# A change to a kernel

A Trainium2 kernel in raw Bass. Each change is traced through the code before it is run; then its result is given, and at the end why.

## The inputs

From the reference program:

~~~python
kernel_name = 'mk_decoder_preln_d2_seqx_r8_ea1fd4'
~~~

The reference program's inputs, by name, type and shape:

~~~text
x: float32 [16, 64, 256]
ctx_2048: float32 [16, 64, 256]
mask_BxSxS2_ff0: float32 [16, 64, 64]
L0_attn_Wq: float32 [256, 256]
L0_attn_Wk: float32 [256, 256]
L0_attn_Wv: float32 [256, 256]
L0_attn_Wo: float32 [256, 256]
L0_xattn_gamma: float32 []
L0_ffn_w_gate: float32 [256, 1024]
L0_ffn_w_up: float32 [256, 1024]
L0_ffn_w_down: float32 [1024, 256]
L1_attn_Wq: float32 [256, 256]
L1_attn_bq: float32 [256]
L1_attn_Wk: float32 [256, 256]
L1_attn_bk: float32 [256]
L1_attn_Wv: float32 [256, 256]
L1_attn_bv: float32 [256]
L1_attn_Wo: float32 [256, 256]
L1_attn_bo: float32 [256]
L1_xattn_wq: float32 [256, 256]
L1_xattn_bq: float32 [256]
L1_xattn_wk: float32 [256, 256]
L1_xattn_bk: float32 [256]
L1_xattn_wv: float32 [256, 256]
L1_xattn_bv: float32 [256]
L1_xattn_wo: float32 [256, 256]
L1_xattn_bo: float32 [256]
L1_ffn_router_w: float32 [16, 256]
L1_ffn_e_bias: float32 [16]
L1_ffn_gate_up_proj: float32 [16, 192, 256]
L1_ffn_down_proj: float32 [16, 256, 96]
L1_ffn_shared_gate_w: float32 [96, 256]
L1_ffn_shared_up_w: float32 [96, 256]
L1_ffn_shared_down_w: float32 [256, 96]
~~~

## The kernel

This version passes the check below. Parts that the changes do not touch are left out, as marked.

~~~python
import numpy as np
import concourse.bass as bass
from concourse import mybir
from contextlib import ExitStack
F32 = mybir.dt.float32
BF16 = mybir.dt.bfloat16
U32 = mybir.dt.uint32
ALU = mybir.AluOpType
ACT = mybir.ActivationFunctionType
AX = mybir.AxisListType
P = 128
B, S, D = 16, 64, 256
TILES = B * S // P
KC = D // P
H, HD = 16, 16
# ... lines 16 to 20 left out
XH, XD = 8, 8
XP = P // XD
XG = 2
XV = 32
# ... lines 25 to 28 left out
PL = 4
GB = I0 // (PL * P)
# ... lines 31 to 33 left out
def constants():
    pos = np.arange(S, dtype=np.float32)
    inv = (1.0 / np.float32(10000.0) ** (np.arange(0, HD, 2, dtype=np.float32) / np.float32(HD))).astype(np.float32)
    ang = np.outer(pos, inv).astype(np.float32)
    cos, sin = np.cos(ang).astype(np.float32), np.sin(ang).astype(np.float32)
    cs = np.stack([cos, cos], -1).reshape(S, HD)
    sn = np.stack([-sin, sin], -1).reshape(S, HD)
    causal = np.where(np.tril(np.ones((S, S), bool)), 0.0, NEG).astype(np.float32)
    head = np.arange(P) // HD
    unit = np.arange(MC * P) // EI
    row, token, pair = np.arange(P)[:, None], np.arange(4 * XD)[None, :], np.arange(4)[None, :]
    place = (row // XV == token // XD) & (row % XV == token % XD)
    total = (row // XV == pair) & (row % XV == XD)
    return {
        "c_ident": np.eye(P, dtype=np.float32),
        "c_rope": np.tile(np.concatenate([cs, sn], 1), (2, 1)).astype(np.float32),
        "c_causal": np.tile(causal, (2, 1)),
        "c_parity": np.stack([head % 2 == 0, head % 2 == 1], 1).astype(np.float32),
        "c_place": np.concatenate([place, total], 1).astype(np.float32),
        "c_iota": np.tile(np.arange(E, dtype=np.float32), (P, 1)),
        "c_expert": np.tile(unit[None, :] == np.arange(E)[:, None], (3, 1)).astype("bfloat16"),
    }
class Kit:
    pass
def allocate(nc, ctx, dram):
    k = Kit()
    k.nc, k.dram = nc, dram
    def sb(name, shape, dt=F32):
        return ctx.enter_context(nc.sbuf_tensor(name, shape, dt))
    k.layer_sems = {}
    def sem(name):
        handle = nc.alloc_semaphore(name=name)
        k.layer_sems.setdefault(name.split("_")[0], []).append(handle)
# ... lines 67 to 69 left out
    k.ctx = sb("ctx", [P, TILES, D])
# ... lines 71 to 78 left out
    k.psum = ctx.enter_context(nc.psum_tensor("psum", [P, 8, 512], F32))
# ... lines 80 to 96 left out
    k.on = [sb(f"on{s}", [P, D]) for s in range(2)]
# ... lines 98 to 106 left out
    k.mask = sb("mask", [P, TILES, S])
    k.gamma = sb("gamma", [P, 1])
# ... lines 109 to 111 left out
    k.vT = [k.pT[s][:, :, :].rearrange("p a n -> p (a n)").rearrange("p (c a d) -> p c a d", c=KC, d=XV) for s in range(2)]
    k.xout = [k.qk[s][:, :] for s in range(2)]
    k.place = sb("place", [P, XC])
    k.xrs = sb("xrs", [P, KC, 4, 4, 1])
    k.negmax = sb("negmax", [P, 2 * XP])
    k.mpart = [sb(f"mpart{s}", [P, P // XP, XP], BF16) for s in range(2)]
# ... lines 118 to 130 left out
    both = region_b[:, 0:operands].bitcast(BF16).rearrange("p (o s a n) -> p o s a n", o=2, s=2, a=XP)
    k.qop, k.kop = [both[:, 0, s] for s in range(2)], [both[:, 1, s] for s in range(2)]
# ... lines 133 to 137 left out
    k.w_ffn = {"gate": region_c[:, 0:KC * I0].rearrange("p (k n) -> p k n", k=KC),
               "up": region_c[:, KC * I0:2 * KC * I0].rearrange("p (k n) -> p k n", k=KC),
               "down": region_c[:, 2 * KC * I0:3 * KC * I0].rearrange("p (g i n) -> p g i n", g=GB, i=PL)}
# ... lines 141 to 151 left out
def wait(eng, sem, value):
    if isinstance(value, int) and value <= 0:
        return
    eng.wait_ge(sem, value)
# ... lines 156 to 158 left out
class Steps:
    def __init__(self, eng, sem, t, per):
        self.eng, self.sem, self.t, self.per, self.n = eng, sem, t, per, 0
    def __call__(self, ins):
        self.n += 1
        ins.then_inc(self.sem, 1)
        self.eng.wait_ge(self.sem, self.t * self.per + self.n)
# ... lines 166 to 179 left out
def norm_rstd(k, nc, pool, t, s, stats_ready, rstd_ready):
    pool.wait_ge(stats_ready, t + 1)
    nc.gpsimd.tensor_tensor(k.rstd[:, s, :], k.varplus[:, s, :], k.halfpow[:, :], ALU.pow).then_inc(rstd_ready, 1)
def transpose_weights(k, name, groups, ready=None):
# ... lines 184 to 187 left out
    with nc.Block() as block:
        @block.tensor
        def _(pe):
            if ready is not None:
                pe.wait_ge(*ready)
            for g, (blocks, dst) in enumerate(groups):
                if g >= 4:
                    pe.wait_ge(copied[g % 2], (g - 4) // 2 + 1)
                for j, b in enumerate(blocks):
                    rows, cols = b.shape
                    last = nc.tensor.transpose(k.psum[0:cols, g % 4, j * P:j * P + rows], b, k.ident[0:rows, 0:rows])
                last.then_inc(turned, 1)
# ... lines 200 to 205 left out
        def _(act):
            for g in range(0, len(groups), 2):
                act.wait_ge(turned, g + 1)
                dst, src = out_of(g)
                nc.scalar.activation(dst, src, ACT.Copy).then_inc(by_act, 1)
        @block.vector
        def _(dve):
            for g in range(1, len(groups), 2):
                dve.wait_ge(turned, g + 1)
                dst, src = out_of(g)
                nc.vector.tensor_copy(dst, src).then_inc(by_dve, 1)
def square_groups(raw, dst):
    return [([raw[:, j, kc * P:(kc + 1) * P] for j in range(KC)],
             dst[:, kc, :].rearrange("p (j n) -> p j n", n=P)) for kc in range(KC)]
ROPE, SELF, CROSS = "rope", "self", "cross"
def pipeline4(eng, iteration):
    def stages(i):
        return [i - d if 0 <= i - d < TILES else None for d in range(4)]
    for i in range(4):
        iteration(*stages(i), i % 2)
    with eng.Fori(0, TILES // 2 - 2) as i:
        for j in range(2):
# ... lines 228 to 234 stand in the diff
             "scores_done softmax_in exp_done pT_turned pT_ready v_ready pv_done on_ready oT_turned oT_ready y_done "
             "x_done norm_steps q_steps back_steps last_steps ctx_ready ctxT_ready").split()
    m = {n: sem(f"{name}_{n}") for n in names}
    (stats_ready, rstd_ready, xn_ready, xT_turned, xnT_ready, qk_done, v_done, q_ready, qkT_turned, qT_ready, kTm_ready,
     scores_done, softmax_in, exp_done, pT_turned, pT_ready, v_ready, pv_done, on_ready, oT_turned, oT_ready, y_done,
     x_done, norm_steps, q_steps, back_steps, last_steps, ctx_ready, ctxT_ready) = (m[n] for n in names)
    SC = k.psum[:, 0:4, :]
    TB, QK, VB, OB = (k.psum[:, b, :] for b in range(4, 8))
    xnT = k.xqT if bf else k.xnT
    scale = 1.0 if bf else 0.25
    norm_per = {ROPE: 2, SELF: 2, CROSS: 7}[kind]
# ... lines 246 to 257 stand in the diff
                pe.wait_ge(xnT_ready, t + 1)
                if kind != SELF:
                    wait(pe, q_ready, t)
                if kind != ROPE:
                    wait(pe, kTm_ready, t)
                if kind == ROPE:
                    for kc in range(KC):
                        last = nc.tensor.matmul(QK, xnT[s][:, kc, :], w["qk"][:, kc, :], start=kc == 0, stop=kc == KC - 1)
                elif kind == SELF:
# ... lines 267 to 275 left out
                if kind == CROSS:
# ... lines 277 to 281 left out
                src = k.ctxT[s] if kind == CROSS else xnT[s]
# ... lines 283 to 367 left out
        def _(act):
            def masked_k(t, s, srcs):
                for c, src in enumerate(srcs):
                    for par in range(2):
                        ins = nc.scalar.activation(k.kTm[s][:, c, par, :], src, ACT.Identity, bias=w["bkm"][:, par, c:c + 1], scale=k.parity[:, par:par + 1])
                ins.then_inc(kTm_ready, 1)
            def values(t, s):
                act.wait_ge(v_done, t + 1)
                wait(act, pv_done, t - 1)
                for par in range(2):
                    for b in range(2):
                        ins = nc.scalar.activation(k.vblk[s][64 * par:64 * par + 64, b, :, 16 * par:16 * par + 16],
                                                   VB[64 * b:64 * b + 64, 0:D].rearrange("k (p c d) -> k p c d", c=2, d=HD)[:, :, par, :],
                                                   ACT.Copy)
                ins.then_inc(v_ready, 1)
            def turned_qk(t, s):
# ... lines 384 to 386 left out
                nc.scalar.activation(k.qkT[s][:, 0:2, :], turned[:, 0:2, :], ACT.Copy, scale=1.0 if kind == ROPE else 0.25).then_inc(qT_ready, 1)
                if kind == ROPE:
                    for par in range(2):
                        ins = nc.scalar.activation(k.kTm[s][:, :, par, :], turned[:, 2:4, :], ACT.Copy, scale=k.parity[:, par:par + 1])
                    ins.then_inc(kTm_ready, 1)
            def products(t, s):
                if kind == SELF:
                    act.wait_ge(qk_done, t + 1)
                    wait(act, scores_done, t - 1)
                    for c in range(2):
                        ins = nc.scalar.activation(k.qkT[s][:, c, :], QK[:, c * P:(c + 1) * P], ACT.Identity, bias=w["bq"][:, c:c + 1])
                    ins.then_inc(qT_ready, 1)
# ... lines 399 to 411 left out
            def turned_probs(t, s):
                act.wait_ge(pT_turned, t + 1)
                wait(act, pv_done, t - 1)
                for hh in range(2):
                    c = s * 256 + hh * P
                    ins = nc.scalar.activation(k.pT[s][:, 4 * hh:4 * hh + 4, :], SC[:, :, c:c + P], ACT.Copy)
                ins.then_inc(pT_ready, 1)
# ... lines 419 to 427 left out
            def iteration(tn, tf, tb, tl, s):
                if tn is not None and kind == CROSS:
                    wait(act, xT_turned, tn - 1)
                    nc.scalar.activation(k.ctxs[s][:, :], k.ctx[:, tn, :], ACT.Copy).then_inc(ctx_ready, 1)
# ... lines 432 to 446 left out
        def _(dve):
# ... lines 448 to 463 left out
            def normalise(t, s, own):
                dve.wait_ge(rstd_ready, t + 1)
                wait(dve, xT_turned, t - 1)
                ins = nc.vector.tensor_scalar(k.xn[s][:, :], k.x[:, t, :], k.moments[:, s, 0:1], k.rstd[:, s, :],
                                              ALU.subtract, ALU.mult)
                if kind == CROSS:
                    own(ins)
                    ins = quantise(own, k.xn[s][:, :], k.sx[:, s, :], k.qscr)
                ins.then_inc(xn_ready, 1)
# ... lines 473 to 492 left out
            def divide(t, s):
# ... lines 494 to 498 left out
                ins = nc.vector.tensor_tensor(k.on[s][:, :].rearrange("p (a c d) -> p a c d", c=2, d=HD),
                                              ov[:, :, 0:32].rearrange("p a (c d) -> p a c d", d=HD),
                                              k.rsum[:, s, :, :].unsqueeze(3).broadcast_to([P, PAIRS, 2, HD]), ALU.mult)
                if kind != ROPE:
                    back(ins)
                    ins = nc.vector.tensor_tensor(k.on[s][:, :], k.on[s][:, :], w["bv"][:, :], ALU.add)
                if kind == CROSS:
                    back(ins)
                    ins = quantise(back, k.on[s][:, :], k.so[:, s, :], k.qscr)
                ins.then_inc(on_ready, 1)
                back.end()
            def add_out(t, s):
# ... lines 511 to 513 left out
                if kind == CROSS:
                    own(nc.vector.scalar_tensor_tensor(k.ytmp[:, :], y, k.so[:, s, :], w["swo"][:, :], ALU.mult, ALU.mult))
                    y = k.ytmp[:, :]
                if kind != ROPE:
# ... lines 518 to 521 left out
            def iteration(tn, tf, tb, tl, s):
# ... lines 523 to 527 left out
                if tf is not None and kind != SELF:
                    finish_q(tf, 1 - s)
                if tn is not None:
                    normalise(tn, s, norm)
                if tl is not None:
                    add_out(tl, 1 - s)
# ... lines 534 to 541 stand in the diff
        step(2 * i + 3, 2 * i + 2, 2 * i + 1, 1)
        step(2 * i + 4, 2 * i + 3, 2 * i + 2, 0)
# ... lines 544 to 549 stand in the diff
    names = ("stats_ready rstd_ready src_ready highs_ready rests_ready mids_ready lows_ready written0 written1 first_loaded0 first_loaded1 last_loaded0 last_loaded1 ctx_turned v_ready "
             "s_done max_ready negmax_parts mt_turned mrow_ready first_rows_in last_rows_in st_done exp_done pv_done xout_ready placed on_ready oT_turned x_done "
             "front_steps part_steps back_steps context_ready ones_set sync_waits").split()
    (stats_ready, rstd_ready, src_ready, highs_ready, rests_ready, mids_ready, lows_ready, written0, written1, first_loaded0, first_loaded1, last_loaded0, last_loaded1, ctx_turned, v_ready,
     s_done, max_ready, negmax_parts, mt_turned, mrow_ready, first_rows_in, last_rows_in, st_done, exp_done, pv_done, xout_ready, placed, on_ready, oT_turned, x_done,
     front_steps, part_steps, back_steps, context_ready, ones_set, sync_waits) = (sem("c0_" + n) for n in names)
# ... lines 556 to 566 left out
    SCALE = float(1.0 / np.sqrt(np.float32(XD)))
    scratch = [[nc.dram_tensor(f"scratch_{o}{s}", (3 * XD, XP, D), BF16).ap() for s in range(2)] for o in "qk"]
    operand = [k.qop, k.kop]
    with nc.Block() as block:
        @block.sync
        def _(sp):
# ... lines 573 to 575 left out
            def write(t, s):
                for j, part_ready in enumerate((highs_ready, mids_ready, lows_ready)):
                    hold(part_ready, t + 1)
                    for o in range(2):
                        rows = slice(j * XD, (j + 1) * XD) if o == 0 else slice(j, 3 * XD, 3)
                        sp.dma_start(scratch[o][s][rows, :, :].rearrange("d a n -> a d n"), k.xpart[s][:, j, o, :]).then_inc(written[s], 16)
            def read(t, s, half):
                hold(written[s], nth(t, s, 96))
                cut = slice(half * HP, (half + 1) * HP)
                for o in range(2):
                    src = scratch[o][s].rearrange("r a n -> r (a n)")[:, half * HP * D:(half + 1) * HP * D].unsqueeze(1 - o)
                    src = src.broadcast_to([3 * XD, 3, HP * D] if o == 0 else [3, 3 * XD, HP * D])
# ... lines 588 to 592 left out
            def step(tp, tf, tb, a):
                if tb is not None:
                    rows(tb, a, 1)
                if tp is not None:
# ... lines 597 to 604 stand in the diff
                if tp is not None:
                    if tb is not None:
                        hold(st_done, GR * tb + GR)
                    read(tp, a, 1)
            pipeline3(sp, step)
        @block.gpsimd
        def _(pool):
            def split_max(t, half):
# ... lines 613 to 617 left out
                own(nc.gpsimd.tensor_tensor(k.mpart[half][:, 0, :], src, zero, ALU.add))
                own(nc.gpsimd.tensor_tensor(src, src, k.mpart[half][:, 0, :], ALU.subtract))
                own(nc.gpsimd.tensor_tensor(k.mpart[half][:, 1, :], src, zero, ALU.add))
                nc.gpsimd.tensor_tensor(k.mpart[half][:, 2, :], src, k.mpart[half][:, 1, :], ALU.subtract).then_inc(negmax_parts, 1)
                own.end()
            def context(t, s):
                wait(pool, lows_ready, t - 1)
                wait(pool, ctx_turned, t - 1)
                nc.gpsimd.tensor_tensor(k.xsrc[s][:, 1, :], k.ctx[:, t, :], k.zero[:, :].broadcast_to([P, D]), ALU.add).then_inc(context_ready, 1)
            def step(tp, tf, tb, a):
                if tp is not None:
                    norm_rstd(k, nc, pool, tp, a, stats_ready, rstd_ready)
# ... lines 630 to 640 left out
        def _(pe):
            def turn_max(t, half):
# ... lines 643 to 648 left out
                nc.tensor.transpose(MT[:, :], k.mpart[half][:, :, :].rearrange("p j m -> p (j m)"), k.identb[:, :]).then_inc(mt_turned, 1)
# ... lines 650 to 682 left out
            def step(tp, tf, tb, a):
                before = tb - 1 if tb is not None and not (isinstance(tb, int) and tb == 0) else None
                for g in range(GR):
                    if tb is not None:
# ... lines 687 to 692 left out
                        for j in range(XG):
                            for lc in range(KC):
                                last = nc.tensor.matmul(ST[g % 2][:, j, lc * D:(lc + 1) * D], k.kop[a][0:XR + 3, XG * g + j, lc * P:(lc + 1) * P],
                                                        k.qop[a][0:XR + 3, XG * g + j, :], start=True, stop=True)
                        last.then_inc(st_done, 1)
                    if tf is not None:
                        if g % (GR // 2) == 0:
                            pe.wait_ge(loaded[g // (GR // 2)][1 - a], nth(tf, 1 - a, 32))
                        for j in range(XG):
                            p = XG * g + j
                            wait(pe, max_ready, XP * tf + p - 1)
                            for qc in range(KC):
                                last = nc.tensor.matmul(SB[p % 2][:, qc, :], k.qop[1 - a][0:XR, p, qc * P:(qc + 1) * P],
                                                        k.kop[1 - a][0:XR, p, :], start=True, stop=True)
# ... lines 707 to 714 left out
                    if before is not None and g == 3:
                        turn_out(before)
                    if tb is not None and g >= 1:
# ... lines 718 to 723 stand in the diff
            turn_out(TILES - 1)
        @block.scalar
        def _(act):
# ... lines 727 to 730 left out
            def turned_values(t, s):
                act.wait_ge(ctx_turned, t + 1)
                wait(act, pv_done, GR * (t - 1))
                nc.scalar.activation(k.vT[s][:, :, :, 0:XD], TB[:, D:2 * D].rearrange("p (c a d) -> p c a d", c=KC, d=XD), ACT.Copy).then_inc(v_ready, 1)
# ... lines 735 to 738 left out
            def step(tp, tf, tb, a):
# ... lines 740 to 762 left out
                    half_out(tb, 1)
            pipeline3(act, step)
# ... lines 765 to 776 stand in the diff
                nc.vector.tensor_scalar(k.xsrc[s][:, 0, :], k.x[:, t, :], k.moments[:, s, 0:1], k.rstd[:, s, :],
                                        ALU.subtract, ALU.mult).then_inc(src_ready, 1)
            def add_out(t):
                dve.wait_ge(oT_turned, t + 1)
                nc.vector.tensor_tensor(k.x[:, t, :], k.x[:, t, :], TB[:, 0:D], ALU.add).then_inc(x_done, 1)
            def divide(t):
                dve.wait_ge(placed, t + 1)
                tv = TB[:, 0:KC * 4 * XC].rearrange("p (q b c) -> p q b c", q=KC, b=4)
                nc.vector.reciprocal(k.xrs[:, :, :, :, 0], tv[:, :, :, 4 * XD:]).then_inc(back_steps, 1)
                dve.wait_ge(back_steps, t + 1)
                for qc in range(KC):
                    ins = nc.vector.tensor_tensor(k.on[0][:, qc * P:(qc + 1) * P].rearrange("p (b a d) -> p b a d", b=4, d=XD),
                                                  tv[:, qc, :, 0:4 * XD].rearrange("p b (a d) -> p b a d", d=XD),
                                                  k.xrs[:, qc, :, :, :].broadcast_to([P, 4, 4, XD]), ALU.mult)
                ins.then_inc(on_ready, 1)
            def step(tp, tf, tb, a):
# ... lines 793 to 806 left out
                            divide(before)
                        if before is not None and p == 4 * XG - 1:
                            add_out(before)
# ... lines 810 to 816 stand in the diff
    nc, sem = k.nc, k.sem
    names = ("stats_ready rstd_ready xn_ready xT_turned xnT_ready gate_done up_done silu_ready prod_ready abs_ready kept_ready "
             "down_done x_done front_steps unit_steps").split()
    (stats_ready, rstd_ready, xn_ready, xT_turned, xnT_ready, gate_done, up_done, silu_ready, prod_ready, abs_ready, kept_ready,
     down_done, x_done, front_steps, unit_steps) = (sem("f0_" + n) for n in names)
    G = [k.psum[:, g, :] for g in range(GB)]
    U = [k.psum[:, 2 + g, :] for g in range(GB)]
    TB, Y = k.psum[:, 4, :], k.psum[:, 5, 0:D]
    hid = [k.ffn_h[g][:, :, :] for g in range(GB)]
    mag = [k.ffn_a[g][:, :, :] for g in range(GB)]
    flat = [k.ffn_h[g][:, :, :].rearrange("p i n -> p (i n)") for g in range(GB)]
    with nc.Block() as block:
        @block.gpsimd
        def _(pool):
            def tile(tf, sf, tb, sb):
                if tf is not None:
                    norm_rstd(k, nc, pool, tf, sf, stats_ready, rstd_ready)
            pipeline(pool, tile)
        @block.tensor
        def _(pe):
            def gate_up(t, s, g):
                wait(pe, silu_ready, 2 * t + g - 1)
                for bank, wt, done in ((G[g], w["gate"], gate_done), (U[g], w["up"], up_done)):
                    if wt is w["up"]:
                        wait(pe, prod_ready, 2 * t + g - 1)
                    for i in range(PL):
# ... lines 843 to 846 left out
            def down(t, g):
# ... lines 848 to 851 left out
                    last = nc.tensor.matmul(Y, k.ffn_h[g][:, i, :], w["down"][:, g, i, :], start=g == 0 and i == 0, stop=g == GB - 1 and i == PL - 1)
                last.then_inc(down_done, 1)
            def tile(tf, sf, tb, sb):
                if tb is not None:
                    if isinstance(tb, int) and tb == 0:
                        pe.wait_ge(k.ffn_in, 3 * 16)
# ... lines 858 to 873 left out
        def _(act):
            def unit(t, g):
                u = 2 * t + g
                act.wait_ge(gate_done, u + 1)
                wait(act, prod_ready, u - 1)
                nc.scalar.activation(k.ffn_s[g][:, :], G[g], ACT.Silu).then_inc(silu_ready, 1)
            def magnitude(t, g):
                u = 2 * t + g
                act.wait_ge(prod_ready, u + 1)
                wait(act, kept_ready, u - 1)
                nc.scalar.activation(mag[g], hid[g], ACT.Abs).then_inc(abs_ready, 1)
            def tile(tf, sf, tb, sb):
                if tf is not None:
                    act.wait_ge(xT_turned, tf + 1)
                    wait(act, up_done, 2 * tf - 2)
                    nc.scalar.activation(k.xnT[sf][:, :, :], TB[:, 0:D].rearrange("p (k n) -> p k n", n=P), ACT.Copy).then_inc(xnT_ready, 1)
            def whole(tf, sf, tb, sb):
                if tb is not None:
                    unit(tb, 0)
                    magnitude(tb, 0)
                tile(tf, sf, tb, sb)
                if tb is not None:
                    unit(tb, 1)
                    magnitude(tb, 1)
            pipeline(act, whole)
        @block.vector
        def _(dve):
# ... lines 901 to 926 left out
            def tile(tf, sf, tb, sb):
                if tf is not None:
                    front = Steps(dve, front_steps, tf, 2)
                    norm_moments(k, nc, front, tf, sf, stats_ready)
                    dve.wait_ge(rstd_ready, tf + 1)
# ... lines 932 to 940 left out
            add_out(TILES - 1)
def expert_weights(k):
# ... lines 943 to 951 left out
    for c in range(0, MC, 2):
        groups.append(([k.raw_d[:, nb, (c + j) * P:(c + j + 1) * P] for j in range(2) for nb in range(2)],
                       k.wd[:, c:c + 2, :].rearrange("p c (b n) -> p (c b) n", n=P)))
# ... lines 955 to 965 stand in the diff
    (stats_ready, rstd_ready, xn_ready, xT_turned, xnT_ready, xall_ready, logits_done, front_steps) = (sem("m0_" + n) for n in names)
    TB, LB = k.psum[:, 4, :], k.psum[:, 5, 0:TILES * E]
    with nc.Block() as block:
        @block.gpsimd
        def _(pool):
            def tile(tf, sf, tb, sb):
                if tf is not None:
                    norm_rstd(k, nc, pool, tf, sf, stats_ready, rstd_ready)
            pipeline(pool, tile)
        @block.tensor
        def _(pe):
            def tile(tf, sf, tb, sb):
                if tf is not None:
                    pe.wait_ge(xn_ready, tf + 1)
                    wait(pe, xnT_ready, tf)
                    for kc in range(KC):
                        last = nc.tensor.transpose(TB[:, kc * P:(kc + 1) * P], k.xn[sf][:, kc * P:(kc + 1) * P], k.ident[:, :])
                    last.then_inc(xT_turned, 1)
                if tb is not None:
                    pe.wait_ge(xnT_ready, tb + 1)
                    for kc in range(KC):
                        last = nc.tensor.matmul(LB[:, bass.ds(tb * E, E)], k.xnT[sb][:, kc, :], k.wr[:, kc, :],
                                                start=kc == 0, stop=kc == KC - 1)
                    last.then_inc(logits_done, 1)
            pipeline(pe, tile)
        @block.scalar
        def _(act):
            def tile(tf, sf, tb, sb):
                if tf is not None:
                    act.wait_ge(xT_turned, tf + 1)
                    wait(act, logits_done, tf - 1)
                    wait(act, xall_ready, tf - 1)
                    nc.scalar.activation(k.xnT[sf][:, :, :], TB[:, 0:D].rearrange("p (k n) -> p k n", n=P), ACT.Copy).then_inc(xnT_ready, 1)
            pipeline(act, tile)
        @block.vector
        def _(dve):
            def tile(tf, sf, tb, sb):
                if tf is not None:
                    front = Steps(dve, front_steps, tf, 2)
                    norm_moments(k, nc, front, tf, sf, stats_ready)
                    dve.wait_ge(rstd_ready, tf + 1)
                    wait(dve, xT_turned, tf - 1)
                    nc.vector.tensor_scalar(k.xn[sf][:, :], k.x[:, tf, :], k.moments[:, sf, 0:1], k.rstd[:, sf, :],
                                            ALU.subtract, ALU.mult).then_inc(xn_ready, 1)
                if tb is not None:
                    dve.wait_ge(xnT_ready, tb + 1)
                    nc.vector.tensor_scalar(k.xall[:, :, tb, :], k.xnT[sb][:, :, :], 1.0, None, ALU.mult).then_inc(xall_ready, 1)
            pipeline(dve, tile)
# ... lines 1014 to 1017 left out
    U = [k.psum[:, 2 + g, :] for g in range(2)]
# ... lines 1019 to 1022 left out
    with nc.Block() as block:
        @block.tensor
        def _(pe):
            def half(v):
                for c in range(MCS):
                    n, g = rows[c], c % 2
                    units = v * MCS + c
                    cols = slice(c * P, c * P + n)
                    xs = k.xall[:, :, :, :].rearrange("p k t n -> p k (t n)")
                    wait(pe, silu_ready, units - 1)
                    for kc in range(KC):
                        last = nc.tensor.matmul(G[g][0:n, :], k.wgu[:, kc, 0, cols], xs[:, kc, bass.ds(v * tok, tok)], start=kc == 0, stop=kc == KC - 1)
                    last.then_inc(gate_done, 1)
                    wait(pe, hid_ready, units - 1)
                    for kc in range(KC):
                        last = nc.tensor.matmul(U[g][0:n, :], k.wgu[:, kc, 1, cols], xs[:, kc, bass.ds(v * tok, tok)], start=kc == 0, stop=kc == KC - 1)
                    last.then_inc(up_done, 1)
                    if c < MC:
                        nc.tensor.matmul(C[g], k.expert[:, cols], k.combT[:, bass.ds(v * tok, tok)], start=True, stop=True).then_inc(comb_done, 1)
                for j in range(HALF):
                    pe.wait_ge(hid_ready, v * MCS + MCS)
                    wait(pe, x_done, v * HALF + j - 1)
                    for c in range(MCS):
                        last = nc.tensor.matmul(Y[j % 2], k.hid[0:rows[c], c, j * P:(j + 1) * P], k.wd[0:rows[c], c, :], start=c == 0, stop=c == MCS - 1)
                    last.then_inc(down_done, 1)
            for v in range(TILES // HALF):
                half(v)
        @block.scalar
        def _(act):
            def half(v):
                for c in range(MCS):
                    n, g = rows[c], c % 2
                    units = v * MCS + c
                    act.wait_ge(gate_done, units + 1)
                    wait(act, prod_done, units - 1)
                    nc.scalar.activation(k.sg[g][0:n, :], G[g][0:n, :], ACT.Silu).then_inc(silu_ready, 1)
            for v in range(TILES // HALF):
                half(v)
        @block.vector
        def _(dve):
            def half(v):
                for c in range(MCS):
                    n, g = rows[c], c % 2
                    units = v * MCS + c
                    dve.wait_ge(silu_ready, units + 1)
                    dve.wait_ge(up_done, units + 1)
                    wait(dve, down_done, v * HALF)
                    ins = nc.vector.tensor_tensor(k.hid[0:n, c, :], k.sg[g][0:n, :], U[g][0:n, :], ALU.mult).then_inc(prod_done, 1)
                    dve.wait_ge(prod_done, units + 1)
                    if c < MC:
                        dve.wait_ge(comb_done, v * MC + c + 1)
                        nc.vector.tensor_tensor(k.hid[:, c, :], k.hid[:, c, :], C[g], ALU.mult).then_inc(hid_ready, 1)
                    else:
                        nc.vector.memset(k.pause[:, :], 0.0).then_inc(hid_ready, 1)
                for j in range(HALF):
                    t = v * HALF + j
                    dve.wait_ge(down_done, t + 1)
                    nc.vector.tensor_tensor(k.x[:, t, :], k.x[:, t, :], Y[j % 2], ALU.add).then_inc(x_done, 1)
            for v in range(TILES // HALF):
                half(v)
        @block.sync
        def _(sp):
            for t in range(TILES):
                sp.wait_ge(x_done, t + 1)
                sp.dma_start(tiles_of(out)[:, t, :], k.x[:, t, :]).then_inc(stored, 16)
            sp.wait_ge(stored, TILES * 16)
def route(k):
# ... lines 1090 to 1092 left out
    with nc.Block() as block:
        @block.scalar
        def _(act):
            nc.scalar.activation(k.score[:, :], LB, ACT.Sigmoid).then_inc(scored, 1)
        @block.vector
        def _(dve):
# ... lines 1099 to 1103 left out
            for t in range(TILES):
                ins = nc.vector.max(k.best[:, t, :], pick[:, t, :])
            own(ins)
            for t in range(TILES):
                ins = nc.vector.max_index(k.besti[:, t, :], k.best[:, t, :], pick[:, t, :])
# ... lines 1109 to 1130 left out
        def _(pe):
            pe.wait_ge(parted, 2)
            for t in range(TILES):
                last = nc.tensor.transpose(CB[:, t * P:(t + 1) * P], k.parts[:, t, :, :].rearrange("p s e -> p (s e)"), k.identb[:, :])
            last.then_inc(turned, 1)
def tiles_of(ap):
    return ap.rearrange("b s n -> (b s) n").rearrange("(t p) n -> p t n", p=P)
def rows_of(ap):
    return ap.rearrange("(j p) n -> p j n", p=P)
ATT_RAW = ("L0_attn_Wq", "L0_attn_Wk", "L0_attn_Wv", "L0_attn_Wo", "L1_attn_Wq", "L1_attn_Wk", "L1_attn_Wv", "L1_attn_Wo",
           "L1_xattn_wq", "L1_xattn_wk", "L1_xattn_wv", "L1_xattn_wo")
def load_experts(k, sp):
    d, loads = k.dram, 0
    for u in range(2):
        for f in range(4):
            i = 0
            while i < EI:
                row = EI * f + i
                n = min(EI - i, P - row % P)
                src = d["L1_ffn_gate_up_proj"][:, u * EI + i:u * EI + i + n, :].rearrange("(g f) i n -> f i g n", f=4)[f]
                sp.dma_start(k.raw_gu[row % P:row % P + n, u, row // P:MC:3, :], src).then_inc(k.moe_in, 16)
                loads += 1
                i += n
    for u, n in enumerate(("L1_ffn_shared_gate_w", "L1_ffn_shared_up_w")):
        sp.dma_start(k.raw_gu[0:EI, u, MC, :], d[n]).then_inc(k.moe_in, 16)
    for nb in range(KC):
        sp.dma_start(k.raw_d[:, nb, 0:MC * P].rearrange("p (e i) -> p e i", i=EI),
                     d["L1_ffn_down_proj"][:, nb * P:(nb + 1) * P, :].rearrange("e p i -> p e i")).then_inc(k.moe_in, 16)
    sp.dma_start(k.raw_d[:, :, MC * P:], rows_of(d["L1_ffn_shared_down_w"])).then_inc(k.moe_in, 16)
    sp.dma_start(k.raw_r[:, :], d["L1_ffn_router_w"]).then_inc(k.moe_in, 16)
# ... lines 1161 to 1167 stand in the diff
    k.raw.update({n: k.raw_att[:, i] for i, n in enumerate(ATT_RAW[4:])})
    k.w1_bqk, k.w1_bv, k.w1_bo = k.sb("w1_bqk", [P, 4]), k.sb("w1_bv", [P, D]), k.sb("w1_bo", [P, D])
    k.w2_bq, k.w2_bk, k.w2_bv, k.w2_bo = k.sb("w2_bq", [P, D]), k.sb("w2_bk", [P, 2]), k.sb("w2_bv", [P, D]), k.sb("w2_bo", [P, D])
    k.bias_in, k.ffn_in, k.moe_in = k.sem("bias_in"), k.sem("ffn_in"), k.sem("moe_in")
    k.first_in, k.ctx_in, k.att_in, k.made = k.sem("first_in"), k.sem("ctx_in"), k.sem("att_in"), k.sem("made")
    with nc.Block() as block:
        @block.sync
        def _(sp):
            for n in ATT_RAW[0:4]:
                sp.dma_start(k.raw[n][:, :, :], rows_of(d[n])).then_inc(k.first_in, 16)
            sp.dma_start(k.ident[:, :], d["c_ident"]).then_inc(k.first_in, 16)
            sp.dma_start(k.x[:, :, :], tiles_of(d["x"])).then_inc(k.first_in, 16)
# ... lines 1180 to 1202 stand in the diff
            nc.vector.memset(k.zero[:, :], 0.0)
            nc.vector.memset(k.ones[:, :], 1.0)
            nc.vector.memset(k.unround[:, :], -ROUND)
            for s in range(2):
                ins = nc.vector.memset(k.vblk[s][:, :, :, :], 0.0)
            ins.then_inc(k.made, 1)
            dve.wait_ge(k.made, 1)
            for s in range(2):
                nc.vector.memset(k.vblk[s][0:64, :, :, 32:33], 1.0)
# ... lines 1212 to 1217 stand in the diff
    with nc.Block() as block:
        @block.vector
        def _(dve):
            dve.wait_ge(k.att_in, 8 * 16)
            own = Steps(dve, steps_done, 0, 7)
            for i, raw in enumerate(raws):
                nc.vector.tensor_reduce(k.wabs[:, 2 * i:2 * i + 2], raw[:, :, :], AX.X, ALU.max, apply_absolute_value=True)
            for by, bk in ((k.w1_bkm, k.w1_bqk[:, 2:4]), (k.w2_bkm, k.w2_bk[:, :])):
# ... lines 1226 to 1231 left out
            for first, last, op0, op1 in ((None, ROUND, ALU.mult, ALU.add), (ROUND, 127.0, ALU.subtract, ALU.min), (-127.0, None, ALU.max, None)):
                for i, raw in enumerate(raws):
                    for j in range(KC):
                        row = raw[:, j, :]
                        by = k.wabs[:, 2 * i + j:2 * i + j + 1] if first is None else first
                        ins = nc.vector.tensor_scalar(row, row, by, last, op0, *([op1] if op1 else []))
                own(ins)
            for i in range(n):
                ins = nc.vector.tensor_scalar(k.diag[:, i, :], k.ident[:, :], k.wscale[:, i:i + 1], None, ALU.mult)
            ins.then_inc(diag_ready, 1)
            dve.wait_ge(spread_done, 1)
            for i, scale in enumerate(scales):
                ins = nc.vector.tensor_copy(scale[:, :], k.psum[:, i, 0:D])
# ... lines 1245 to 1247 left out
        def _(pe):
            pe.wait_ge(diag_ready, 1)
            for i in range(2 * len(raws)):
                last = nc.tensor.matmul(k.psum[:, i // 2, (i % 2) * P:(i % 2 + 1) * P], k.ones[:, :], k.diag[:, i, :], start=True, stop=True)
            last.then_inc(spread_done, 1)
def attention_weights(k, w0):
    nc, d, raw, sb = k.nc, k.dram, k.raw, k.sb
    k.w1_bkm, k.w2_bkm = sb("w1_bkm", [P, 2, 2]), sb("w2_bkm", [P, 2, 2])
    w1 = {"qk": w0["qk"], "v": w0["v"], "o": w0["o"], "bq": k.w1_bqk[:, 0:2], "bkm": k.w1_bkm, "bv": k.w1_bv, "bo": k.w1_bo}
    w2 = {"q": sb("w2_q", [P, KC, D], BF16), "k": sb("w2_k", [P, KC, D]), "v": sb("w2_v", [P, KC, D]), "o": sb("w2_o", [P, KC, D], BF16),
          "swq": sb("w2_swq", [P, D]), "swo": sb("w2_swo", [P, D]), "bq": k.w2_bq, "bkm": k.w2_bkm, "bv": k.w2_bv, "bo": k.w2_bo}
    k.wabs, k.wscale, k.diag = sb("wabs", [P, 4]), sb("wscale", [P, 4]), sb("diag", [P, 4, P])
    quantise_weights(k, [raw["L1_xattn_wq"], raw["L1_xattn_wo"]], [w2["swq"], w2["swo"]])
    groups = []
    for n, dst in (("L1_attn_Wq", w1["qk"][:, :, 0:D]), ("L1_attn_Wk", w1["qk"][:, :, D:2 * D]), ("L1_attn_Wv", w1["v"]), ("L1_attn_Wo", w1["o"]),
                   ("L1_xattn_wq", w2["q"]), ("L1_xattn_wk", w2["k"]), ("L1_xattn_wv", w2["v"]), ("L1_xattn_wo", w2["o"])):
        groups += square_groups(raw[n], dst)
    transpose_weights(k, "w1", groups)
    return w1, w2
def decoder(nc, dram, out, layers="012345"):
    ctx = ExitStack()
    with ctx:
        k = allocate(nc, ctx, dram)
        setup(k)
        w0 = {"qk": k.sb("w0_qk", [P, KC, 2 * D]), "v": k.sb("w0_v", [P, KC, D]), "o": k.sb("w0_o", [P, KC, D])}
        raw = k.raw
# ... lines 1274 to 1280 stand in the diff
            sparse_ffn(k, k.w_ffn)
# ... lines 1282 to 1290 stand in the diff
LAYERS = "012345"
_INS = ['x', 'ctx_2048', 'mask_BxSxS2_ff0', 'L0_attn_Wq', 'L0_attn_Wk', 'L0_attn_Wv', 'L0_attn_Wo', 'L0_xattn_gamma',
        'L0_ffn_w_gate', 'L0_ffn_w_up', 'L0_ffn_w_down', 'L1_attn_Wq', 'L1_attn_bq', 'L1_attn_Wk', 'L1_attn_bk',
        'L1_attn_Wv', 'L1_attn_bv', 'L1_attn_Wo', 'L1_attn_bo', 'L1_xattn_wq', 'L1_xattn_bq', 'L1_xattn_wk',
        'L1_xattn_bk', 'L1_xattn_wv', 'L1_xattn_bv', 'L1_xattn_wo', 'L1_xattn_bo', 'L1_ffn_router_w', 'L1_ffn_e_bias',
        'L1_ffn_gate_up_proj', 'L1_ffn_down_proj', 'L1_ffn_shared_gate_w', 'L1_ffn_shared_up_w', 'L1_ffn_shared_down_w']
def kernel(**inputs):
# ... lines 1298 to 1300 left out
    arrays, dram = {}, {}
    for name, a in {**{n: inputs[n] for n in _INS}, **constants()}.items():
        a = np.ascontiguousarray(a)
        arrays[name + "_dram"] = a
        dram[name] = nc.dram_tensor(name + "_dram", a.shape, mybir.dt.from_np(a.dtype), kind="ExternalInput").ap()
    out = nc.dram_tensor("out_dram", (B, S, D), F32, kind="ExternalOutput").ap()
    decoder(nc, dram, out, LAYERS)
    return run(nc, [arrays], core_ids=[0]).results[0]["out_dram"]
~~~

## The check

Each version is built for the chip and then run in the instruction-level simulator with its race detector on. The run must end, and the outputs must be finite and agree with the reference within bounds. A version can fail by a data race, a semaphore race, a deadlock, NaN or inf, wrong values, a read of memory that it has not written, or a refusal by the build. The simulator fills memory that was never written with NaN and refuses most reads of bytes that still belong to an earlier tile.

## Change 1, to the kernel above

~~~diff
--- before.py
+++ after.py
@@ -228,7 +228,7 @@
             iteration(*(2 * i + (4 + j - d) for d in range(4)), j)
     for i in range(TILES, TILES + 3):
         iteration(*stages(i), i % 2)
-def attention(k, name, kind, w):
+def attention(k, name, kind, w, load=None, fill=None):
     nc, sem = k.nc, k.sem
     bf = kind == CROSS
     names = ("stats_ready rstd_ready xn_ready xT_turned xnT_ready qk_done v_done q_ready qkT_turned qT_ready kTm_ready "
@@ -246,12 +246,19 @@
     back_per = {ROPE: 3, SELF: 4, CROSS: 9}[kind]
     last_per = {ROPE: 0, SELF: 1, CROSS: 2}[kind]
     with nc.Block() as block:
+        @block.sync
+        def _(sp):
+            if load is not None:
+                load(sp)
         @block.gpsimd
         def _(pool):
             def iteration(tn, tf, tb, tl, s):
                 if tn is not None:
                     norm_rstd(k, nc, pool, tn, s, stats_ready, rstd_ready)
             pipeline4(pool, iteration)
+            if fill is not None:
+                pool.wait_ge(rstd_ready, TILES)
+                fill(pool)
         @block.tensor
         def _(pe):
             def products(t, s):
@@ -534,8 +541,10 @@
                 if tb is not None:
                     divide(tb, s)
             pipeline4(dve, iteration)
-def pipeline3(eng, step):
+def pipeline3(eng, step, after_first=None):
     step(0, None, None, 0)
+    if after_first is not None:
+        after_first()
     step(1, 0, None, 1)
     step(2, 1, 0, 0)
     with eng.Fori(0, 2) as i:
@@ -544,6 +553,10 @@
     step(7, 6, 5, 1)
     step(None, 7, 6, 0)
     step(None, None, 7, 1)
+def set_ones(k, pool):
+    k.nc.gpsimd.memset(k.kop[0][64:96, :, :], 1.0).then_inc(k.made, 1)
+    pool.wait_ge(k.made, 2)
+    k.nc.gpsimd.memset(k.kop[1][64:96, :, :], 1.0)
 def channel_attention(k):
     assert TILES == 8
     nc, sem = k.nc, k.sem
@@ -597,8 +610,6 @@
                     write(tp, a)
                     if tb is not None:
                         hold(st_done, GR * tb + GR // 2)
-                    else:
-                        sp.wait_ge(ones_set, 1)
                     read(tp, a, 0)
                 if tf is not None:
                     rows(tf, 1 - a, 0)
@@ -718,6 +729,7 @@
                         values(tb, a, g - 1)
                 if tb is not None:
                     values(tb, a, GR - 1)
+            pe.wait_ge(ones_set, 1)
             pipeline3(pe, step)
             pe.wait_ge(x_done, TILES - 1)
             turn_values(TILES - 1)
@@ -765,12 +777,12 @@
         @block.vector
         def _(dve):
             nc.vector.tensor_scalar(k.place[:, 0:4 * XD], k.place[:, 0:4 * XD], k.gamma[:, :], None, ALU.mult)
-            for s in range(2):
-                nc.vector.memset(k.vT[s][:, :, :, XD:XD + 1], 1.0)
-                nc.vector.memset(k.vT[s][:, :, :, XD + 1:], 0.0)
-                nc.vector.memset(k.mpart[s][:, 3:, :], 0.0)
-                ins = nc.vector.memset(k.kop[s][64:96, :, :], 1.0)
-            ins.then_inc(ones_set, 1)
+            def constants():
+                for s in range(2):
+                    nc.vector.memset(k.vT[s][:, :, :, XD:XD + 1], 1.0)
+                    nc.vector.memset(k.vT[s][:, :, :, XD + 1:], 0.0)
+                    ins = nc.vector.memset(k.mpart[s][:, 3:, :], 0.0)
+                ins.then_inc(ones_set, 1)
             def normalise(t, s):
                 wait(dve, lows_ready, t - 1)
                 dve.wait_ge(rstd_ready, t + 1)
@@ -810,7 +822,7 @@
                 elif before is not None:
                     divide(before)
                     add_out(before)
-            pipeline3(dve, step)
+            pipeline3(dve, step, constants)
             divide(TILES - 1)
             add_out(TILES - 1)
 def sparse_ffn(k, w):
@@ -955,11 +967,6 @@
     groups.append(([k.raw_d[:, nb, MC * P:MC * P + EI] for nb in range(2)], k.wd[0:EI, MC, :].rearrange("p (b n) -> p b n", n=P)))
     groups.append(([k.raw_r[:, kc * P:(kc + 1) * P] for kc in range(KC)], k.wr[:, :, :]))
     transpose_weights(k, "w3", groups, (k.moe_in, k.moe_loads * 16))
-def fetch_experts(k):
-    with k.nc.Block() as block:
-        @block.sync
-        def _(sp):
-            k.moe_loads = load_experts(k, sp)
 def experts(k, out):
     nc, sem = k.nc, k.sem
     names = ("stats_ready rstd_ready xn_ready xT_turned xnT_ready xall_ready logits_done front_steps").split()
@@ -1161,7 +1168,7 @@
     sp.dma_start(k.ebias[:, :], d["L1_ffn_e_bias"].partition_broadcast(P)).then_inc(k.moe_in, 16)
     sp.dma_start(k.iota[:, :], d["c_iota"]).then_inc(k.moe_in, 16)
     sp.dma_start(k.expert[:, :], d["c_expert"]).then_inc(k.moe_in, 16)
-    return loads + 2 + KC + 5
+    k.moe_loads = loads + 2 + KC + 5
 def setup(k):
     nc, d = k.nc, k.dram
     k.raw = {n: k.raw_first[:, i] for i, n in enumerate(ATT_RAW[0:4])}
@@ -1180,23 +1187,7 @@
             sp.dma_start(k.rope[:, :, :], d["c_rope"].rearrange("p (a f) -> p a f", a=2)).then_inc(k.first_in, 16)
             sp.dma_start(k.causal[:, :], d["c_causal"]).then_inc(k.first_in, 16)
             sp.dma_start(k.parity[:, :], d["c_parity"]).then_inc(k.first_in, 16)
-            sp.dma_start(k.ctx[:, :, :], tiles_of(d["ctx_2048"])).then_inc(k.ctx_in, 16)
-            sp.dma_start(k.place[:, :], d["c_place"]).then_inc(k.ctx_in, 16)
-            sp.dma_start(k.mask[:, :, :], tiles_of(d["mask_BxSxS2_ff0"])).then_inc(k.ctx_in, 16)
-            for n in ATT_RAW[4:]:
-                sp.dma_start(k.raw[n][:, :, :], rows_of(d[n])).then_inc(k.att_in, 16)
-            for buf, n in ((k.w1_bv, "L1_attn_bv"), (k.w1_bo, "L1_attn_bo"), (k.w2_bq, "L1_xattn_bq"), (k.w2_bv, "L1_xattn_bv"), (k.w2_bo, "L1_xattn_bo"), (k.gamma, "L0_xattn_gamma")):
-                sp.dma_start(buf[:, :], d[n].partition_broadcast(P)).then_inc(k.bias_in, 16)
-            with nc.allow_non_contiguous_dma(reason="256 biases, one to a partition"):
-                for buf, n in ((k.w1_bqk[:, 0:2], "L1_attn_bq"), (k.w1_bqk[:, 2:4], "L1_attn_bk"), (k.w2_bk[:, :], "L1_xattn_bk")):
-                    sp.dma_start(buf, d[n].rearrange("(c p) -> p c", p=P)).then_inc(k.bias_in, 16)
-            for n, i in (("L0_ffn_w_gate", "gate"), ("L0_ffn_w_up", "up")):
-                sp.dma_start(k.w_ffn[i], rows_of(d[n])).then_inc(k.ffn_in, 16)
-            sp.dma_start(k.w_ffn["down"].rearrange("p g i n -> p g (i n)"),
-                         d["L0_ffn_w_down"].rearrange("(g p i) n -> p g (i n)", g=GB, i=PL)).then_inc(k.ffn_in, 16)
             sp.wait_ge(k.first_in, 9 * 16)
-            sp.wait_ge(k.ctx_in, 3 * 16)
-            sp.wait_ge(k.bias_in, 9 * 16)
         @block.vector
         def _(dve):
             nc.vector.memset(k.halfpow[:, :], -0.5)
@@ -1212,6 +1203,24 @@
                 nc.vector.memset(k.vblk[s][64:128, :, :, 33:34], 1.0)
             dve.wait_ge(k.first_in, 9 * 16)
             nc.vector.tensor_copy(k.identb[:, :], k.ident[:, :])
+def load_later_weights(k, sp):
+    nc, d = k.nc, k.dram
+    sp.dma_start(k.ctx[:, :, :], tiles_of(d["ctx_2048"])).then_inc(k.ctx_in, 16)
+    sp.dma_start(k.place[:, :], d["c_place"]).then_inc(k.ctx_in, 16)
+    sp.dma_start(k.mask[:, :, :], tiles_of(d["mask_BxSxS2_ff0"])).then_inc(k.ctx_in, 16)
+    for n in ATT_RAW[4:]:
+        sp.dma_start(k.raw[n][:, :, :], rows_of(d[n])).then_inc(k.att_in, 16)
+    for buf, n in ((k.w1_bv, "L1_attn_bv"), (k.w1_bo, "L1_attn_bo"), (k.w2_bq, "L1_xattn_bq"), (k.w2_bv, "L1_xattn_bv"), (k.w2_bo, "L1_xattn_bo"), (k.gamma, "L0_xattn_gamma")):
+        sp.dma_start(buf[:, :], d[n].partition_broadcast(P)).then_inc(k.bias_in, 16)
+    with nc.allow_non_contiguous_dma(reason="256 biases, one to a partition"):
+        for buf, n in ((k.w1_bqk[:, 0:2], "L1_attn_bq"), (k.w1_bqk[:, 2:4], "L1_attn_bk"), (k.w2_bk[:, :], "L1_xattn_bk")):
+            sp.dma_start(buf, d[n].rearrange("(c p) -> p c", p=P)).then_inc(k.bias_in, 16)
+    for n, i in (("L0_ffn_w_gate", "gate"), ("L0_ffn_w_up", "up")):
+        sp.dma_start(k.w_ffn[i], rows_of(d[n])).then_inc(k.ffn_in, 16)
+    sp.dma_start(k.w_ffn["down"].rearrange("p g i n -> p g (i n)"),
+                 d["L0_ffn_w_down"].rearrange("(g p i) n -> p g (i n)", g=GB, i=PL)).then_inc(k.ffn_in, 16)
+    sp.wait_ge(k.ctx_in, 3 * 16)
+    sp.wait_ge(k.bias_in, 9 * 16)
 def quantise_weights(k, raws, scales):
     nc = k.nc
     steps_done, diag_ready, spread_done = (k.sem("wq_" + n) for n in "steps_done diag_ready spread_done".split())
@@ -1274,7 +1283,7 @@
         if "0" in layers:
             transpose_weights(k, "w0", square_groups(raw["L0_attn_Wq"], w0["qk"][:, :, 0:D]) + square_groups(raw["L0_attn_Wk"], w0["qk"][:, :, D:2 * D])
                               + square_groups(raw["L0_attn_Wv"], w0["v"]) + square_groups(raw["L0_attn_Wo"], w0["o"]))
-            attention(k, "a0", ROPE, w0)
+            attention(k, "a0", ROPE, w0, lambda sp: load_later_weights(k, sp), lambda pool: set_ones(k, pool))
         if "1" in layers:
             channel_attention(k)
         if "2" in layers:
@@ -1282,9 +1291,8 @@
         if "3" in layers:
             release(k, "c0")
             w1, w2 = attention_weights(k, w0)
-        fetch_experts(k)
         if "3" in layers:
-            attention(k, "a1", SELF, w1)
+            attention(k, "a1", SELF, w1, lambda sp: load_experts(k, sp))
             attention(k, "a2", CROSS, w2)
         expert_weights(k)
         experts(k, out)
~~~

### Trace

1. The hunks, in order.
- `attention` gains `load` and `fill`: a sync body calls `load(sp)`, and Pool waits `rstd_ready` >= 8 and then calls `fill(pool)`.
- `pipeline3` gains `after_first`, called after `step(0, None, None, 0)`.
- New `set_ones`: two Pool memsets of `k.kop[s][64:96, :, :]`, using semaphore `made`.
- SP in `channel_attention` loses its wait on `ones_set`. PE gains `pe.wait_ge(ones_set, 1)` before its pipeline.
- DVE moves its memsets of `vT` and `mpart` into `constants()`, run after step 0. The `kop` memset leaves DVE.
- `fetch_experts` goes; `load_experts` sets `k.moe_loads` itself and runs in `a1`.
- `setup` loses the loads on `ctx_in`, `att_in`, `bias_in` and `ffn_in`, with two waits. `load_later_weights` holds them and runs in `a0`.
- `decoder` passes the lambdas.

2. `first_in` in `setup`: the loads left are four weights, `ident`, `x`, `rope`, `causal` and `parity`. That is nine, and both remaining waits ask 9*16 = 144. The count agrees.

3. Moved loads: does a consumer come before them? `ctx_in` gets three increments of 16 and SP waits 48. `bias_in` gets six broadcasts plus three column loads, so 144, and SP waits 144. Both waits stand at the end of the `a0` sync body, so the block cannot end before they are met. The printed readers of `k.place` and `k.gamma` are in `channel_attention`, which follows, and so is one of `k.ctx`. The `mask` and the `w1_` and `w2_` biases belong to layers after that. The ROPE kind has `norm_per` 2, and the printed `k.ctx` read is under `kind == CROSS`. `att_in` gets eight loads, met by `dve.wait_ge(k.att_in, 8 * 16)` in `quantise_weights`. `ffn_in` gets gate, up and down, met by `pe.wait_ge(k.ffn_in, 3 * 16)`. Every load keeps a wait.

4. Do the later loads land on bytes in use? Before, `att_in` and `ffn_in` were not waited in `setup`, so those DMAs could be in flight all through `w0` and `a0`. Their new window, from the start of `a0`, lies inside the old one. `ctx`, `mask` and the biases used to be complete before `a0` and had to keep their data through it. Nothing in `a0` can write those bytes, or the earlier version would have lost them. No new overlap arises here.

5. `set_ones` in `a0`. In `setup` the DVE increment `ins.then_inc(k.made, 1)` brings `made` to 1. The Pool memset of `kop[0]` brings it to 2, and `pool.wait_ge(k.made, 2)` is met by that increment only, since the first belongs to a finished block. There is no clear of `made` in the printed lines. The count closes and no hang follows.

6. Pool before that: `rstd_ready` rises once per tile through `norm_rstd`. `pipeline4` covers tn 0..3, then 4..7 in `Fori(0, 2)` with two halves, then none. The total is 8, so `pool.wait_ge(rstd_ready, TILES)` is met.

7. Operand legality of the memset: `kop[s]` is `both[:, 1, s]`, shape [128, 16, 256] in bf16 in SBUF, partitions 64 to 95. The Trainium skill page on GPSIMD lists `memset` among that engine's operations, and PSUM, which it bars, is not touched here. The two memsets touch different slots and depend on nothing from each other, so the Q7 cores need no order between them.

8. Does `kop` share bytes with anything live in `a0`? `kop` sits in `region_b[:, 0:operands]`. `raw_att` is loaded before channel attention and read after it, and `w_ffn` likewise in `region_c`, so both must be disjoint from `kop`, which that layer fills. `raw_first` is last read by `transpose_weights` "w0", a block that ends before `a0`. The printed aliases of attention buffers are `vT` on `pT` and `xout` on `qk`; neither is `kop`. The remaining views of `region_b` are on lines left out, so an alias with another `a0` buffer cannot be excluded from the page. No printed line shows one. The `vT` memsets, which would have clobbered live `pT`, stayed in `c0`.

9. SP without the `ones_set` wait. `read(tp, a, 0)` writes `kop` rows from the scratch, 3*3*8 = 72 rows by the broadcast shape, so rows 64..71 are written by the memset and then by DMA. The order now comes from the end of block `a0`. The second memset has no increment. Is a block end enough? `setup` ends with `nc.vector.tensor_copy(k.identb[:, :], k.ident[:, :])` and the `vblk` memsets of 1.0, also without increments, and PE or ACT touch those buffers in later blocks with no semaphore on them. So the order across blocks likely covers completion of unsignalled compute work. Rows 72..74, read by PE through `XR + 3`, keep the 1.0 written in `a0`.

10. PE and `constants()`: could there be a cycle? PE is blocked until DVE has finished step(0, None, None, 0). That step does the moments and `normalise(0, 0)`, which needs `rstd_ready` >= 1 from Pool; `lows_ready` at -1 is skipped. Pool step 0 runs `norm_rstd`, and its `context(0)` skips both waits. The splitting semaphores, `highs_ready`, `mids_ready` and `lows_ready`, feed SP writes and come from the unprinted parts of ACT and Pool steps. A cycle would need one of them to wait for PE with only tp = 0 set. The PE step itself guards its printed work with `tf` or `tb`, both None at step 0, so PE produces nothing there that DVE step 0 could wait for in any version. PE work for step 1 needs `qop` loaded, which needs the parts of tile 0, not the other way about. No cycle.

11. The memset data. `ones_set` is raised on the last `mpart` memset. DVE is one in-order queue, but an earlier memset's completion matters too; the Trainium skill page on VectorE says a held next op starts only when the pipe empties, with a warning about visibility of tails. The earlier version signalled once after a run of memsets as well. The `vT` memsets are followed by another memset before the increment, and PE's first read of `vT` comes at least two pipeline steps later, behind many DVE semaphores raised after it. `mpart` slot 0 sits two instructions further back still.

12. Other writers: ACT `turned_values` writes `vT[..., 0:XD]` after `ctx_turned`, which PE raises after `ones_set`, so it follows the memsets. Pool writes `mpart[:, 0:3]`, disjoint from `3:`, and its input derives from PE scores. `ones_set` is raised once and has one printed wait.

13. Experts. `fetch_experts` issued the loads and had no wait, so they already ran through `a1` and `a2`. Issuing them inside `a1` comes after the "w1" transposes, as before. `k.moe_loads` is set while `a1` is built, ahead of its use in `expert_weights`. `return` is gone and no caller uses a result.

14. Weighing: all counts close, each moved load keeps its wait, and no cycle was found. The riskiest new access is the Pool memset of `kop` during `a0`. The block end before `channel_attention` closes it on the DMA side; the unseen views of `region_b` are the residual risk, with a race as the outcome if one is live. The forecast is a pass.

Verdict before the run: it passes the check (chance of passing: 85 in 100).

### Result

The version passed the check.

## Why change 1 passed

A near version failed with a data race:

~~~text
RaceCondition: Serialization hazard (Pool instruction with Q7 core 4 writing SBUF partitions 64-79 then Pool instruction with Q7 core 0 writing SBUF partitions 64-79): the earlier instruction is Pool instruction #13 and engine Pool is only synchronized with Pool instructions through #12 when the current instruction issues; two Q7 cores both reading, or both writing, the same 16 SBUF partitions at the same time can corrupt data and hang the Pool engine (seen on trn2 hardware). Make the Pool engine wait for the earlier instruction's completion before it issues the current one.
Earlier instruction:
[cut]
~~~

From that version to this one:

~~~diff
--- before.py
+++ after.py
@@ -258,4 +258,5 @@
             pipeline4(pool, iteration)
             if fill is not None:
+                pool.wait_ge(rstd_ready, TILES)
                 fill(pool)
         @block.tensor
@@ -553,7 +554,8 @@
     step(None, 7, 6, 0)
     step(None, None, 7, 1)
-def set_ones(k):
-    for s in range(2):
-        k.nc.gpsimd.memset(k.kop[s][64:96, :, :], 1.0)
+def set_ones(k, pool):
+    k.nc.gpsimd.memset(k.kop[0][64:96, :, :], 1.0).then_inc(k.made, 1)
+    pool.wait_ge(k.made, 2)
+    k.nc.gpsimd.memset(k.kop[1][64:96, :, :], 1.0)
 def channel_attention(k):
     assert TILES == 8
@@ -1282,5 +1284,5 @@
             transpose_weights(k, "w0", square_groups(raw["L0_attn_Wq"], w0["qk"][:, :, 0:D]) + square_groups(raw["L0_attn_Wk"], w0["qk"][:, :, D:2 * D])
                               + square_groups(raw["L0_attn_Wv"], w0["v"]) + square_groups(raw["L0_attn_Wo"], w0["o"]))
-            attention(k, "a0", ROPE, w0, lambda sp: load_later_weights(k, sp), lambda pool: set_ones(k))
+            attention(k, "a0", ROPE, w0, lambda sp: load_later_weights(k, sp), lambda pool: set_ones(k, pool))
         if "1" in layers:
             channel_attention(k)
~~~

The tight spot is the moved memset of `k.kop[0][64:96, :, :]` following `norm_rstd` on Pool. Cores are counted from the operand's start partition. The `tensor_tensor` into `k.rstd[:, s, :]` starts at 0, so core 4 writes partitions 64-79; the memset starts at 64, so core 0 writes the same partitions. The buffers differ, yet two cores then write one group of 16 partitions. That rule comes from the message. The skill's GPSIMD page adds that consecutive Pool instructions are no barrier between cores.

The near version called `fill(pool)` directly after the last `norm_rstd`, and its message names core 4 then core 0 on 64-79, with Pool synchronized only through #12. The message's detail is cut, so #13 is likely the last `norm_rstd` and the later instruction the first memset. `pool.wait_ge(rstd_ready, TILES)` makes Pool wait for the eighth completion (TILES = 8) before the memset issues.

The two memsets both start at 64, so the same cores take the same partitions in each. The core pair in the message does not fit them; a version with only the `made` wait removed is not shown. The earlier kernel did the `kop` memset on DVE, so this Pool pair did not exist.

On a chip. No chip run of this version is shown, and a pass in the simulator leaves that open.

The trace in hindsight. The forecast was right, but the deciding risk was never examined, so the pass was reached on other grounds. Step 6 counted that "`pool.wait_ge(rstd_ready, TILES)` is met" (4 tiles plus 4 in the loop, 8) without asking what it orders. Step 7 weighed the Q7 cores only between the two memsets, by data dependence; the core map by start partition, 0 against 64, was not applied to `norm_rstd` and the memset. Its ground, separate slots with no dependence, is not enough, since the pair in the message also writes separate buffers; what spares the two memsets from that hazard is their shared start at 64. Steps 8, 9 and 10 rested partly on left-out lines: the other views of `region_b`, the block-end ordering and the unprinted step bodies. In the simulator the result settles those doubts: no race on `kop` and no deadlock was reported.

To carry over. When a compute instruction moves to Pool with an operand that starts at a different partition from the Pool instruction before it, map each one's cores from its own start and look for a wait on the earlier one's completion, even where the buffers are unrelated.
